# A change to a kernel

A Trainium2 kernel in Tile for eight cores. Each change is traced through the code before it is run; then its result is given, and at the end why.

## The inputs

From the reference program:

~~~python
kernel_name = 'mk_seq_postln_d1_jaxref_r8_49c361'
_drawn_inputs = setup_float32
def setup_float32(seed: int=0):
    np.random.seed(seed)
    _w = jnp.asarray
    def _L0_attn_setup():
        import jax, jax.numpy as jnp
        import numpy as np
        N_HEAD = 16
        N_EMBED = 256
        N_BLOCK = 256
        THETA = 10000.0
        def _rope_cos_sin(n_head, head_dim):
            freqs = THETA ** (-(jnp.arange(0, head_dim, 2, dtype=jnp.float32) / head_dim))
            t = jnp.arange(n_head, dtype=jnp.float32)
            ang = jnp.outer(t, freqs)
            return (jnp.cos(ang)[None, :, None, :], jnp.sin(ang)[None, :, None, :])
        def _apply_rope(x, cos, sin):
            B, H, T, hd = x.shape
            xp = x.reshape(B, H, T, hd // 2, 2)
            a, b = (xp[..., 0], xp[..., 1])
            out = jnp.stack([a * cos - b * sin, a * sin + b * cos], axis=-1)
            return out.reshape(B, H, T, hd)
        key = jax.random.key(0)
        ks = jax.random.split(key, 5)
        E = N_EMBED
        x = jax.random.normal(ks[0], (2, 256, E), dtype=jnp.float32)
        s = 1.0 / np.sqrt(E)
        w_attn = jax.random.normal(ks[1], (E, 3 * E), dtype=jnp.float32) * s
        b_attn = jnp.zeros((3 * E,), dtype=jnp.float32)
        w_proj = jax.random.normal(ks[2], (E, E), dtype=jnp.float32) * s
        b_proj = jnp.zeros((E,), dtype=jnp.float32)
        return {'x': x, 'w_attn': w_attn, 'b_attn': b_attn, 'w_proj': w_proj, 'b_proj': b_proj}
    _L0_attn_in = _L0_attn_setup()
    def _L0_ffn_setup():
        import jax, jax.numpy as jnp
        import numpy as np
        D_MODEL = 256
        FFN = 512
        N_EXPERTS = 8
        TOP_K = 2
        key = jax.random.key(0)
        k1, k2, k3, k4 = jax.random.split(key, 4)
        scale = 0.02
        hidden_states = jax.random.normal(k1, (4, 128, D_MODEL), dtype=jnp.float32)
        router_w = jax.random.normal(k2, (N_EXPERTS, D_MODEL), dtype=jnp.float32) * scale
        ws = jax.random.normal(k3, (N_EXPERTS, 2 * FFN, D_MODEL), dtype=jnp.float32) * scale
        w2s = jax.random.normal(k4, (N_EXPERTS, D_MODEL, FFN), dtype=jnp.float32) * scale
        return {'hidden_states': hidden_states, 'router_w': router_w, 'ws': ws, 'w2s': w2s}
    _L0_ffn_in = _L0_ffn_setup()
    _d = {'L0_attn_x': _L0_attn_in['x'], 'L0_attn_w_attn': _L0_attn_in['w_attn'], 'L0_attn_b_attn': _L0_attn_in['b_attn'], 'L0_attn_w_proj': _L0_attn_in['w_proj'], 'L0_attn_b_proj': _L0_attn_in['b_proj'], 'L0_ffn_router_w': _L0_ffn_in['router_w'], 'L0_ffn_ws': _L0_ffn_in['ws'], 'L0_ffn_w2s': _L0_ffn_in['w2s']}
    _x0 = _d['L0_attn_x']
    _d['L0_attn_x'] = jax.random.normal(jax.random.fold_in(jax.random.key(0), 1), (4, 512, 256), dtype=_x0.dtype)
    del _x0
    return _d
def setup_float32(seed=0):
    import zlib
    import numpy as np
    out = dict(_drawn_inputs(seed))
    spreads = {'L0_attn_b_attn': (0.0, 0.751), 'L0_attn_b_proj': (0.0, 0.1)}
    factors = {'L0_ffn_router_w': 3.812, 'L0_ffn_ws': 3.319, 'L0_ffn_w2s': 3.322}
    for name, (base, spread) in spreads.items():
        noise = np.random.default_rng([zlib.crc32(name.encode()), seed]).standard_normal(out[name].shape)
        drawn = base * np.exp(spread * noise) if base else spread * noise
        out[name] = jnp.asarray(drawn.astype(out[name].dtype))
    for name, factor in factors.items():
        out[name] = (out[name] * factor).astype(out[name].dtype)
    return out
def setup_inputs():
    return {k: jnp.asarray(v).astype(jnp.bfloat16) for k, v in setup_float32(0).items()}
~~~

## The kernel

This version passes the check below. Parts that the changes do not touch are left out, as marked.

~~~python
from contextlib import ExitStack
import concourse.bass as bass
from concourse import mybir
BF = mybir.dt.bfloat16
FH = mybir.dt.float16
F32 = mybir.dt.float32
U32 = mybir.dt.uint32
I32 = mybir.dt.int32
ALU = mybir.AluOpType
AX = mybir.AxisListType
ACTF = mybir.ActivationFunctionType
NEG = -1.0e30
EPS = 1e-5
LIM2 = 75.0 * 75.0
H, HD, E, D, T, CAP = 16, 16, 8, 256, 512, 64
# ... lines 16 to 27 left out
class Banks:
    def __init__(self, pool, banks):
        self.pool, self.banks, self.n = pool, banks, 0
    def tile(self, shape, dtype, name, tag=None):
        bank = self.banks[self.n % len(self.banks)]
        self.n += 1
        return self.pool.tile(shape, dtype, name=f"{name}_b{bank}_{self.n}", offset=2048 * bank)
def safe_path(nc, ins, pools, g, res):
    const, work, psS, psM, psO = pools
    x, w_attn, b_attn = ins["L0_attn_x"], ins["L0_attn_w_attn"], ins["L0_attn_b_attn"]
    id_b, ones, brow, wp, rw_sb = g["id_b"], g["ones"], g["brow"], g["wp"], g["rw_sb"]
    wsT, w2T, mhalf, wa = g["wsT"], g["w2T"], g["mhalf"], g["wa"]
    x_sb = const.tile([128, 4, D], BF, name="x_sb")
    h_sp = g["h_sp"]
    for pos, blk in enumerate((h_sp, 1 - h_sp, 3 - h_sp, 2 + h_sp)):
# ... lines 43 to 81 left out
    h_v = g["h_v"]
# ... lines 83 to 92 left out
    xT = const.tile([128, 2, T], BF, name="xT_s")
    for pos in range(4):
        p = psM.tile([128, 2, 128], BF, name="pm", tag="pm")
        for k in range(2):
            nc.tensor.transpose(p[:, k, :], x_sb[:, pos, k * 128:(k + 1) * 128], id_b[:])
        nc.vector.tensor_copy(xT[:, :, pos * 128:(pos + 1) * 128], p[:])
    kT = const.tile([128, 4, T], BF, name="kT_s")
    qT = const.tile([128, 4, 2, 128], BF, name="qT_s")
    xq = xT[:].rearrange("p k (s two t) -> p k s two t", s=2, two=2)
    for c in range(4):
        p = psM.tile([128, T], F32, name="pm", tag="pm")
# ... lines 104 to 106 left out
        nc.vector.tensor_copy(kT[:, c, :], p[:])
# ... lines 108 to 112 left out
    v = const.tile([128, 4, H, 17], BF, name="v_s")
    nc.vector.memset(v[:], 16.0)
    for pos in range(4):
        p = psM.tile([128, H, HD], F32, name="pm", tag="pm")
        for k in range(2):
            nc.tensor.matmul(p[:], xT[:, k, pos * 128:(pos + 1) * 128], wa[:, k, 2 * D:3 * D],
                             start=k == 0, stop=False)
        nc.tensor.matmul(p[:], ones[:], brow[:, 2 * D:3 * D], start=False, stop=True)
        nc.vector.tensor_copy(v[:, pos, :, 0:HD], p[:])
    def attention(s):
        n = 2 * (s + 1)
        diag = 2 * s
        negm = work.tile([128, H, 32], BF, name="negm", tag="negm")
        nc.vector.memset(negm[:], 0.0)
        qa = work.tile([128, 4, 128], BF, name="qa", tag="qa")
        o = psO.tile([128, H, 17], F32, name="po", tag="po")
        for c in range(4):
            for half in range(2):
                p = psS.tile([128, 2, 512], F32, name="ps", tag="ps")
                for jj in range(2):
                    r = slice(32 * (2 * half + jj), 32 * (2 * half + jj) + 32)
                    nc.tensor.matmul(p[:, jj, 0:n * 128], qT[r, c, s, :], kT[r, c, 0:n * 128],
# ... lines 135 to 139 left out
                nc.vector.tensor_reduce(negm[:, hh:hh + 2, 16:17], p[:, :, 0:n * 128], axis=AX.X,
# ... lines 141 to 143 left out
            nc.vector.tensor_tensor(qa[:, c, :], p[:], qT[:, c, s, :], op=ALU.add)
        for c in range(4):
            for half in range(2):
                p = psS.tile([128, 2, 512], F32, name="ps", tag="ps")
                for b in range(n):
                    for jj in range(2):
                        r = slice(32 * (2 * half + jj), 32 * (2 * half + jj) + 32)
                        nc.tensor.matmul(p[:, jj, b * 128:(b + 1) * 128], kT[r, c, b * 128:(b + 1) * 128],
                                         qa[r, c, :], start=True, stop=True)
                hh = 4 * c + 2 * half
                pT = work.tile([128, 2, 4, 128], BF, name="pT_s", tag="pT_s")
                nc.scalar.activation(pT[:, :, 0:n, :].rearrange("p h b q -> p h (b q)"), p[:, :, 0:n * 128], ACTF.Exp)
                nc.gpsimd.affine_select(out=pT[:, :, diag, :], in_=pT[:, :, diag, :],
                                        pattern=[[0, 2], [1, 128]], base=0, channel_multiplier=-1,
                                        compare_op=ALU.is_ge, fill=0.0)
                for jj in range(2):
                    for b in range(n):
                        nc.tensor.matmul(o[:, hh + jj, :], pT[:, jj, b, :], v[:, b, hh + jj, :],
                                         start=b == 0, stop=b == n - 1)
        rec = work.tile([128, H, 1], F32, name="rec_s", tag="rec_s")
        nc.vector.reciprocal(rec[:], o[:, :, 16:17])
        on = work.tile([128, H, HD], BF, name="on_s", tag="on_s")
        nc.vector.tensor_tensor(on[:], o[:, :, 0:HD], rec[:].to_broadcast([128, H, HD]), op=ALU.mult)
        oT = work.tile([128, 2, 128], BF, name="oT_s", tag="oT_s")
# ... lines 168 to 173 left out
        nc.tensor.matmul(y[:], ones[:], brow[:, 3 * D:4 * D], start=False, stop=False)
# ... lines 175 to 179 left out
    comb = const.tile([128, 2, E], F32, name="comb_s")
    acc = const.tile([128, 2, D], F32, name="acc_s")
    def post(s, y):
        layernorm(nc, work, x2[:, s, :], y[:], mhalf)
# ... lines 184 to 186 left out
        x2f = work.tile([128, 2, 128], F32, name="x2f_s", tag="x2f_s")
        nc.vector.tensor_copy(x2T[:, :, s, :], p[:])
        nc.vector.tensor_copy(x2f[:], p[:])
        lg = psM.tile([128, E], F32, name="pm", tag="pm")
        for k in range(2):
            nc.tensor.matmul(lg[:], x2f[:, k, :], rwT[:, k, :], start=k == 0, stop=k == 1)
        ls = work.tile([128, E], F32, name="ls_s", tag="ls_s")
        nc.vector.tensor_copy(ls[:], lg[:])
        top = work.tile([128, 8], F32, name="top_s", tag="top_s")
        idx = work.tile([128, 8], U32, name="idx_s", tag="idx_s")
        idf = work.tile([128, 2], F32, name="idf_s", tag="idf_s")
        nc.vector.max_with_indices(top[:], idx[:], ls[:])
        nc.vector.tensor_copy(idf[:], idx[:, 0:2])
        dl = work.tile([128, 1], F32, name="dl_s", tag="dl_s")
        w = work.tile([128, 2], F32, name="w_s", tag="w_s")
        nc.vector.tensor_tensor(dl[:], top[:, 0:1], top[:, 1:2], op=ALU.subtract)
        nc.scalar.activation(dl[:], dl[:], ACTF.Tanh, scale=0.5)
        nc.vector.tensor_scalar(w[:, 0:1], dl[:], 0.5, 0.5, op0=ALU.mult, op1=ALU.add)
        nc.vector.tensor_scalar(w[:, 1:2], dl[:], -0.5, 0.5, op0=ALU.mult, op1=ALU.add)
        c2 = work.tile([128, E], F32, name="c2_s", tag="c2_s")
        nc.vector.tensor_scalar(comb[:, s, :], iota8[:], idf[:, 0:1], w[:, 0:1], op0=ALU.is_equal, op1=ALU.mult)
        nc.vector.tensor_scalar(c2[:], iota8[:], idf[:, 1:2], w[:, 1:2], op0=ALU.is_equal, op1=ALU.mult)
        nc.vector.tensor_tensor(comb[:, s, :], comb[:, s, :], c2[:], op=ALU.add)
    def moe(e, s):
        p = psS.tile([128, 2, 4, 128], F32, name="ps", tag="ps")
        for gu in range(2):
            for i in range(4):
                for k in range(2):
                    nc.tensor.matmul(p[:, gu, i, :], wsT(e, k, 4 * gu + i),
                                     x2T[:, k, s, :], start=k == 0, stop=k == 1)
        sg = work.tile([128, 4, 128], BF, name="sg_s", tag="sg_s")
        nc.scalar.activation(sg[:], p[:, 0], ACTF.Silu)
        hT = work.tile([128, 4, 128], BF, name="hT_s", tag="hT_s")
        nc.vector.tensor_tensor(hT[:], p[:, 1], sg[:], op=ALU.mult)
        y = psO.tile([128, D], F32, name="po", tag="po")
        for i in range(4):
            nc.tensor.matmul(y[:], hT[:, i, :], w2T(e, i), start=i == 0, stop=i == 3)
        prev = x2[:, s, :] if e == 0 else acc[:, s, :]
        nc.vector.scalar_tensor_tensor(acc[:, s, :], y[:], comb[:, s, e:e + 1], prev, op0=ALU.mult, op1=ALU.add)
    for s in range(2):
        post(s, attention(s))
    for s in range(2):
        for e in range(E):
            moe(e, s)
    for s in range(2):
        layernorm(nc, work, res[:, s, :], acc[:, s, :], mhalf)
def kernel(tc, ins, outs):
# ... lines 234 to 239 left out
    with ExitStack() as st:
        const = st.enter_context(tc.sbuf_pool(name="const", bufs=1))
        work = st.enter_context(tc.sbuf_pool(name="work", bufs=2))
        big = st.enter_context(tc.sbuf_pool(name="big", bufs=4))
        psum = st.enter_context(tc.psum_pool(name="psum", bufs=1))
        st.enter_context(tc.manual_schedule())
        def bank(b, shape, dtype, name):
            return psum.tile(shape, dtype, name=name, offset=2048 * b)
        x_nat = const.tile([128, 4, D], BF, name="x_nat")
        nc.sync.dma_start(out=x_nat[:], in_=x[0].rearrange("(n p) d -> p n d", p=128))
# ... lines 250 to 253 left out
        rw_sb = const.tile([E, D], BF, name="rw_sb")
        nc.sync.dma_start(out=rw_sb[:], in_=rw[:, :])
# ... lines 256 to 262 left out
        bp = const.tile([128, 1, D], BF, name="bp")
        nc.scalar.dma_start(out=bv[:, 0], in_=b_attn[2 * D:3 * D].partition_broadcast(128))
        nc.scalar.dma_start(out=bp[:, 0], in_=b_proj[:].partition_broadcast(128))
# ... lines 266 to 274 left out
        warm = const.tile([128, 512], BF, name="warm")
        nc.vector.memset(warm[:], 0.0)
# ... lines 277 to 280 left out
        ind2 = ind[:].rearrange("p a b -> p (a b)")
        mhalf = const.tile([128, 1], F32, name="mhalf")
        nc.vector.memset(mhalf[:], -0.5)
        h_v = nc.vector.snap(nc.vector.partition_id() % 2)
        ones = const.tile([128, 128], BF, name="ones")
        nc.vector.memset(ones[:], 1.0)
        tri = const.tile([128, 128], BF, name="tri")
        nc.vector.memset(tri[:], 1.0)
        v = const.tile([128, 5, H, 17], FH, name="v")
# ... lines 290 to 292 left out
        nc.vector.memset(lim[:, 0:8], float(CAP) + 0.5)
        nc.vector.memset(lim[:, 8:10], -127.5)
        nc.vector.memset(lim[:, 10:11], 256.5)
        tiny = const.tile([128, 1], F32, name="tiny")
        nc.scalar.activation(tiny[:], mhalf[:], ACTF.Exp)
        nc.gpsimd.affine_select(out=id_b[:], in_=id_b[:], pattern=[[-1, 128]], base=0,
                                channel_multiplier=1, compare_op=ALU.is_equal, fill=0.0)
        par_i = const.tile([128, 1], I32, name="par_i")
        nc.gpsimd.iota(par_i[:], pattern=[[0, 1]], base=0, channel_multiplier=1)
        nc.gpsimd.affine_select(out=ind[:], in_=ind[:], pattern=[[-16, 8], [0, 16]], base=0,
                                channel_multiplier=1, compare_op=ALU.is_ge, fill=0.0)
        nc.gpsimd.affine_select(out=ind[:], in_=ind[:], pattern=[[16, 8], [0, 16]], base=15,
                                channel_multiplier=-1, compare_op=ALU.is_ge, fill=0.0)
        id_h = const.tile([128, 128], FH, name="id_h")
        nc.gpsimd.tensor_copy(id_h[:], id_b[:])
        nc.gpsimd.affine_select(out=tri[:], in_=tri[:], pattern=[[1, 128]], base=-1,
                                channel_multiplier=-1, compare_op=ALU.is_ge, fill=0.0)
        iom = const.tile([128, CAP], BF, name="iom")
        nc.gpsimd.iota(iom[:], pattern=[[1, CAP]], base=-128, channel_multiplier=0,
                       allow_small_or_imprecise_dtypes=True)
        brx = const.tile([128, 2, E], FH, name="brx")
        nc.gpsimd.memset(brx[:], 0.0)
        wpx = const.tile([128, 2, D + E], FH, name="wpx")
        nc.gpsimd.tensor_copy(wpx[:, :, 0:D], wp[:])
        d0 = bank(0, [128, 512], F32, "d0")
        for i in range(7):
            nc.tensor.matmul(d0[:], warm[:, 0:128], warm[:], start=True, stop=True)
        meo = const.tile([128, 2], F32, name="meo")
        nc.vector.tensor_scalar(par_i[:], par_i[:], 16, None, op0=ALU.bitwise_and)
        nc.vector.tensor_scalar(meo[:, 0:1], par_i[:], 8, None, op0=ALU.is_lt)
        nc.vector.tensor_scalar(meo[:, 1:2], par_i[:], 8, None, op0=ALU.is_gt)
        xT = const.tile([128, 2, T], BF, name="xT")
        px = [bank(6 + i, [128, 2, 2, 128], BF, f"px{i}") for i in range(2)]
        for n in range(4):
            for k in range(2):
                nc.tensor.transpose(px[n // 2][:, n % 2, k, :], x_nat[:, n, k * 128:(k + 1) * 128], id_b[:])
        for pos, blk in enumerate((h_v, 1 - h_v, 1 - h_v, h_v)):
            src = px[pos // 2][:, bass.ds(blk, 1)].rearrange("p o k t -> p (o k) t")
# ... lines 331 to 355 stand in the diff
                    nc.tensor.matmul(pq[s][:, c, :], wa[:, k, 128 * c:128 * (c + 1)],
                                     xT[:, k, 256 * s:256 * s + 128], start=k == 0, stop=False)
                nc.tensor.matmul(pq[s][:, c, :], brow[:, 128 * c:128 * (c + 1)], ones[:], start=False, stop=True)
        def k_proj(c):
            for k in range(2):
                nc.tensor.matmul(pk[c][:], wa[:, k, D + 128 * c:D + 128 * (c + 1)], xT[:, k, :],
                                 start=k == 0, stop=k == 1)
        def v_proj(pv, half):
            for i in range(2):
                pos = 2 * half + i
                for k in range(2):
                    nc.tensor.matmul(pv[:, i], xT[:, k, pos * 128:(pos + 1) * 128], wa[:, k, 2 * D:3 * D],
                                     start=k == 0, stop=k == 1)
        def v_out(pv, half):
            nc.vector.tensor_tensor(v[:, 2 * half:2 * half + 2, :, 0:HD], pv[:],
                                    bv[:].rearrange("p o (h d) -> p o h d", h=H).to_broadcast([128, 2, H, HD]),
                                    op=ALU.add)
        def bound(s):
# ... lines 374 to 385 stand in the diff
            t, kap, qap, dests, diag, s = rounds[r_no]
            p = bank(2 * (r_no % 2), [128, 2, 2, 2, 128], F32, f"ps{r_no}")
            for c in range(2):
                for jj in range(2):
                    r = slice(32 * (2 * t + jj), 32 * (2 * t + jj) + 32)
# ... lines 391 to 399 stand in the diff
                                        channel_multiplier=-1, compare_op=ALU.is_ge, fill=0.0)
            return pT
        def pv_acc(r_no, pT):
            t, kap, qap, dests, diag, _ = rounds[r_no]
            for c in range(2):
                for jj in range(2):
                    for e in range(2):
                        hh = 8 * c + 4 * t + 2 * jj + e
                        for s, vap in dests:
                            nc.tensor.matmul(o[s][:, hh, :], pT[:, jj, c, e, :], vap[:, hh, :],
                                             start=not begun[s], stop=True, skip_group_check=True)
                            begun[s] = True
        def q_of(s):
            return lambda r, c: qz[r, s, c]
        def k_of(pos):
            return lambda r, c: kT[r, c, pos * 128:(pos + 1) * 128]
        kvar = const.tile([128, 2, 128], FH, name="kvar")
        qvar = const.tile([128, 1, 512], FH, name="qvar")
        qvar4 = qvar[:].rearrange("p o (c e t) -> p (o c) e t", c=2, e=2)
# ... lines 419 to 475 stand in the diff
        x2h = [const.tile([128, D], FH, name=f"x2h{s}") for s in range(2)]
        frow = const.tile([1, 2, 11], F32, name="frow")
        xg = [const.tile([128, 2, E, CAP], FH, name=f"xg{s}") for s in range(2)]
        wT = [const.tile([128, 4, 128], FH, name=f"wT{s}") for s in range(2)]
        sel = [const.tile([128, E, CAP], BF, name=f"sel{s}") for s in range(2)]
        sw = [const.tile([128, E, CAP], FH, name=f"sw{s}") for s in range(2)]
        on = [const.tile([128, H, HD], FH, name=f"on{s}") for s in range(2)]
        top = [const.tile([128, 8], F32, name=f"top{s}") for s in range(2)]
        rs = [const.tile([128, 1], F32, name=f"rs{s}") for s in range(2)]
        dl = [const.tile([128, 1], F32, name=f"dl{s}") for s in range(2)]
        m1 = [const.tile([128, E], F32, name=f"m1{s}") for s in range(2)]
# ... lines 487 to 499 stand in the diff
            nc.vector.tensor_copy(rwcT[:], p[:])
        def r3():
            p = bank(4, [128, 2], F32, "pbp")
            for j in range(2):
                nc.tensor.matmul(p[:, j:j + 1], brow[:, 3 * D + 128 * j:3 * D + 128 * (j + 1)], ones[:, 0:1],
                                 start=True, stop=True)
            nc.vector.tensor_copy(bpT[:], p[:])
            p = bank(5, [128, 2, E], F32, "pwx")
            for k in range(2):
                for g in range(2):
                    for j in range(2):
                        nc.tensor.matmul(p[:, k, :], wpT[:, j, k * 128:(k + 1) * 128], rwcT[:, g, j, :],
                                         start=g + j == 0, stop=g + j == 2)
            nc.vector.tensor_copy(wpx[:, :, D:D + E], p[:])
        def r4():
            p = bank(4, [1, E], F32, "pbx")
# ... lines 516 to 519 left out
            nc.vector.tensor_tensor(brx[0:1, 1, :], p[:], brx[0:1, 0, :], op=ALU.subtract)
        def y_pre(s, b):
            y[s] = bank(b, [128, D + E], F32, f"y{s}")
            nc.tensor.matmul(y[s][:, 0:D], id_h[:], xb[:, s, :], start=True, stop=True)
            for g in range(2):
                for k in range(2):
                    nc.tensor.matmul(y[s][:, D:D + E], xT[:, k, 256 * s:256 * s + 128], rwcT[:, g, k, :],
                                     start=False, stop=True, skip_group_check=True)
                nc.tensor.matmul(y[s][:, D:D + E], ones[:], brx[:, g, :], start=False, stop=True,
                                 skip_group_check=True)
        def c1_norm(s):
            rec = work.tile([128, H, 1], F32, name="rec", tag="rec")
            nc.vector.reciprocal(rec[:], o[s][:, :, 16:17])
            nc.vector.tensor_tensor(on[s][:], o[s][:, :, 0:HD], rec[:].to_broadcast([128, H, HD]), op=ALU.mult)
        def c2_transpose(s, b):
            p = bank(b, [128, 2, 128], FH, f"po{s}")
            for k in range(2):
                nc.tensor.transpose(p[:, k, :], on[s][:, 8 * k:8 * k + 8, :], id_h[:])
            oT[s] = work.tile([128, 2, 128], FH, name="oT", tag="oT")
            nc.vector.tensor_copy(oT[s][:], p[:])
        def c3_proj(s):
# ... lines 541 to 551 stand in the diff
            rk = bank(b, [128, E], F32, f"rk{s}")
            nc.tensor.matmul(rk[:], tri[:], mx[s][:, 0:8], start=True, stop=True)
            pos = work.tile([128, E], BF, name="pos", tag="pos")
            nc.vector.scalar_tensor_tensor(pos[:], mx[s][:, 0:8], -128.0, rk[:], op0=ALU.mult, op1=ALU.add)
            for hf in range(2):
                es = slice(4 * hf, 4 * hf + 4)
                nc.vector.tensor_tensor(sel[s][:, es], pos[:, es].unsqueeze(2).to_broadcast([128, 4, CAP]),
                                        iom[:].unsqueeze(1).to_broadcast([128, 4, CAP]), op=ALU.is_equal)
            nc.vector.tensor_scalar(x2h[s][:], y[s][:, 0:D], mv[s][:, 0:1], rs[s][:], op0=ALU.subtract, op1=ALU.mult)
# ... lines 561 to 578 stand in the diff
            nc.vector.tensor_scalar(cw1[:], m1[s][:], th[:], None, op0=ALU.mult)
            cw = work.tile([128, E], FH, name="cw", tag="cw")
            nc.vector.scalar_tensor_tensor(cw[:], mx[s][:, 0:8], wl[:], cw1[:], op0=ALU.mult, op1=ALU.add)
            nc.gpsimd.tensor_tensor(sw[s][:], sel[s][:], cw[:].unsqueeze(2).to_broadcast([128, E, CAP]), op=ALU.mult)
        def c7_flag(s, b):
            cn = bank(b, [1, 10], F32, f"cn{s}")
            nc.tensor.matmul(cn[:], ones[:, 0:1], mx[s][:], start=True, stop=True)
            nc.vector.tensor_copy(frow[:, s, 0:8], cn[:, 0:8])
            nc.vector.tensor_scalar(frow[:, s, 8:10], cn[:, 8:10], -1.0, None, op0=ALU.mult)
            nc.vector.tensor_reduce(frow[:, s, 10:11], cn[:, 0:8], axis=AX.X, op=ALU.add)
        def c8_weights(s, b):
            p = bank(b, [128, 4, 128], FH, f"pw{s}")
            for q in range(4):
                nc.tensor.transpose(p[:, q, :], sw[s][:, 2 * q:2 * q + 2, :], id_h[:])
            nc.scalar.copy(wT[s][:], p[:])
        hTs, pes = {}, {}
        def gu(s, e, b):
            p = bank(b, [128, 2, 4, CAP], F32, f"pe{s}{e}")
            for g in range(2):
                for i in range(4):
                    for k in range(2):
# ... lines 600 to 624 stand in the diff
        pTs = {}
        def fill(n):
            for _ in range(n):
                nc.tensor.matmul(o[1][:], warm[:, 0:128], warm[:, 0:H * 17], start=False, stop=True,
                                 skip_group_check=True)
        def step(r, mid=None):
            pTs[r] = ex(r, ps[r])
            if r + 2 < len(rounds):
                ps[r + 2] = qk(r + 2)
            if mid:
                mid()
            if r and rounds[r - 1][4]:
                pv_acc(r - 1, pTs[r - 1])
# ... lines 638 to 715 stand in the diff
        combine(1, 3, accB)
        flag = nc.values_load(bad[0:1, 0:1], min_val=0, max_val=1)
        h_sp = nc.sync.snap(nc.sync.partition_id() % 2)
        with tc.If(flag > 0, preferred_fallthrough_block=False):
# ... lines 720 to 726 stand in the diff
        ov = out[:, :, :].rearrange("b (k p) f -> k p b f", p=128)
        with tc.collective(replica_groups=[list(range(8))], shared_outs=[a[:] for a in allo], sems=2) as cc:
            for s in range(2):
                if s == 1:
                    layernorm(nc, work, fin[1][:], accB[:], mhalf)
                cc.remote_dma_broadcast_einops(allo[s][:], fin[s][:], remote_sem=cc.sems[s], repeat="R p f -> S p R f")
            for s in range(2):
                cc.wait_inc(cc.sems[s], 16, acquire=[allo[s][:]])
        for s in range(2):
            av = allo[s][:].rearrange("p (b h) f -> h p b f", h=2)
            for hh in range(2):
                blk = hh if s == 0 else 3 - hh
                (nc.sync if s == 0 or hh == 0 else nc.scalar).dma_start(out=ov[blk], in_=av[hh])
~~~

## The check

Each version is built for the chip and then run in the instruction-level simulator with its race detector on. The run must end, and the outputs must be finite and agree with the reference within bounds. A version can fail by a data race, a semaphore race, a deadlock, NaN or inf, wrong values, a read of memory that it has not written, or a refusal by the build. The simulator fills memory that was never written with NaN and refuses most reads of bytes that still belong to an earlier tile. Tile gives a tile its slot at its first write; tiles of one tag take their slots in the order in which the code first writes them, while other ready work may be reordered; a deadlock over slots is found when the kernel is built. The race detector takes semaphore waits and drains, with what follows from them, as order. Queue order serves between TensorE's matmuls and transposes, except in the row-tile case below; on another engine it does not order a compute instruction's write after an earlier compute instruction's read, whatever the distance. It also counts as data races, when nothing orders them, two engines on one PSUM bank and 32-partition quadrant, reads included; two matmuls from different row tiles of one tiling mode into one bank and quadrant; and two Pool instructions in which different Q7 cores both read or both write the same 16 partitions, the cores being counted from each operand's start partition. A wait on an engine's compute instruction covers its earlier compute instructions. Most reads of SBUF or PSUM bytes last written under another tensor's name are refused, padding included.

## Change 1, to the kernel above

~~~diff
--- before.py
+++ after.py
@@ -331,25 +331,27 @@
             nc.vector.tensor_copy(xT[:, :, pos * 128:(pos + 1) * 128], src)
         rst = const.tile([E, 6], F32, name="rst")
         rmv = const.tile([E, 2], F32, name="rmv")
-        nc.vector.bn_stats(rst[:], rw_sb[:])
-        nc.vector.bn_aggr(rmv[:], rst[:])
         rwc = const.tile([E, 2, D], FH, name="rwc")
         rwf = const.tile([E, D], F32, name="rwf")
-        nc.gpsimd.tensor_scalar(rwf[:], rw_sb[:], rmv[:, 0:1], None, op0=ALU.subtract)
-        nc.gpsimd.tensor_copy(rwc[:, 0, :], rwf[:])
-        nc.gpsimd.tensor_tensor(rwc[:, 1, :], rwf[:], rwc[:, 0, :], op=ALU.subtract)
+        def r0():
+            nc.vector.bn_stats(rst[:], rw_sb[:])
+            nc.vector.bn_aggr(rmv[:], rst[:])
+            nc.gpsimd.tensor_scalar(rwf[:], rw_sb[:], rmv[:, 0:1], None, op0=ALU.subtract)
+            nc.gpsimd.tensor_copy(rwc[:, 0, :], rwf[:])
+            nc.gpsimd.tensor_tensor(rwc[:, 1, :], rwf[:], rwc[:, 0, :], op=ALU.subtract)
         mx = [const.tile([128, 10], BF, name=f"mx{s}") for s in range(2)]
         qz = const.tile([128, 2, 2, 2, 128], FH, name="qz")
         kT = const.tile([128, 2, T], FH, name="kT")
         sqk = const.tile([128, 2, T], BF, name="sqk")
         km2 = const.tile([128, 2], F32, name="km2")
         qm2 = const.tile([128, 2, 2], F32, name="qm2")
-        pq = [bank(4, [128, 2, 128], F32, "pq0"), bank(7, [128, 2, 128], F32, "pq1")]
-        pqn = [bank(5, [128, 2, 128], F32, "pqn0"), bank(6, [128, 2, 128], F32, "pqn1")]
-        pk = [bank(0, [128, T], F32, "pk0"), bank(2, [128, T], F32, "pk1")]
-        pkn = [bank(1, [128, T], F32, "pkn0"), bank(3, [128, T], F32, "pkn1")]
+        pq = [bank(0, [128, 2, 128], F32, "pq0"), bank(4, [128, 2, 128], F32, "pq1")]
+        pqn = [bank(1, [128, 2, 128], F32, "pqn0"), bank(5, [128, 2, 128], F32, "pqn1")]
+        pk = [bank(6, [128, T], F32, "pk0"), bank(7, [128, T], F32, "pk1")]
+        pkn = [bank(2, [128, T], F32, "pkn0"), bank(3, [128, T], F32, "pkn1")]
         sqq = [const.tile([128, 2, 128], BF, name=f"sqq{s}") for s in range(2)]
-        sc = const.tile([128, 2], F32, name="sc")
+        sc = const.tile([128, 1], F32, name="sc")
+        ok = const.tile([128, 2], F32, name="ok")
         def q_proj(s):
             for c in range(2):
                 for k in range(2):
@@ -374,12 +376,6 @@
             for c in range(2):
                 nc.vector.tensor_scalar(mx[s][:, 8 + c:9 + c], km2[:, c:c + 1], qm2[:, s, c:c + 1], LIM2,
                                         op0=ALU.mult, op1=ALU.is_le)
-        def scale(s, b):
-            cnt = bank(b, [128, 1], F32, f"cnt{s}")
-            terms = [(i, c) for i in range(s + 1) for c in range(2)]
-            for n, (i, c) in enumerate(terms):
-                nc.tensor.matmul(cnt[:], ones[:], mx[i][:, 8 + c:9 + c], start=n == 0, stop=n == len(terms) - 1)
-            nc.vector.tensor_scalar(sc[:, s:s + 1], cnt[:], 256.0 * (s + 1) - 0.5, None, op0=ALU.is_gt)
         rounds = []
         begun = [False, False]
         def qk(r_no):
@@ -391,9 +387,8 @@
                     nc.tensor.matmul(p[:, jj, c], kap(r, c), qap(r, c), start=True, stop=True)
             return p
         def ex(r_no, p):
-            s = rounds[r_no][5]
             pT = big.tile([128, 2, 2, 2, 128], BF, name="pT", tag="pT")
-            nc.scalar.activation(pT[:], p[:], ACTF.Exp, scale=sc[:, s:s + 1])
+            nc.scalar.activation(pT[:], p[:], ACTF.Exp, scale=sc[:] if rounds[r_no][5] else 1.0)
             if rounds[r_no][4]:
                 pf = pT[:].rearrange("p a b e q -> p (a b e) q")
                 nc.gpsimd.affine_select(out=pf, in_=pf, pattern=[[0, 8], [1, 128]], base=0,
@@ -419,57 +414,65 @@
         vvar = const.tile([128, 2, H * 17], FH, name="vvar")
         vvar4 = vvar[:].rearrange("p s (h d) -> p s h d", h=H)
         var = [(t, lambda r, c: kvar[r, c], lambda r, c: qvar4[r, c],
-                [(0, vvar4[:, 0]), (1, vvar4[:, 1])], False, 1) for t in range(2)]
-        dgB = [(t, k_of(2), q_of(1), [(1, v[:, 2])], True, 1) for t in range(2)]
+                [(0, vvar4[:, 0]), (1, vvar4[:, 1])], False, False) for t in range(2)]
+        dgB = [(t, k_of(2), q_of(1), [(1, v[:, 2])], True, False) for t in range(2)]
         for t in range(2):
-            rounds.append((t, k_of(0), q_of(0), [(0, v[:, 0])], True, 0))
-        rounds += [dgB[0], var[0], var[1], dgB[1]]
+            rounds.append((t, k_of(0), q_of(0), [(0, v[:, 0])], True, True))
+        rounds += var + dgB
         for t in range(2):
             for pos in (0, 1):
-                rounds.append((t, k_of(pos), q_of(1), [(1, v[:, pos])], False, 1))
+                rounds.append((t, k_of(pos), q_of(1), [(1, v[:, pos])], False, False))
+        def q_sq(s):
+            nc.scalar.activation(sqq[s][:], pq[s][:], ACTF.Square)
+        q_proj(0)
+        q_sq(0)
+        q_proj(1)
+        q_sq(1)
         k_proj(0)
         nc.scalar.activation(sqk[:, 0, :], pk[0][:], ACTF.Square)
         k_proj(1)
         nc.scalar.activation(sqk[:, 1, :], pk[1][:], ACTF.Square)
-        q_proj(0)
-        nc.scalar.activation(sqq[0][:], pq[0][:], ACTF.Square)
-        nc.tensor.matmul(pkn[0][:], ind2, sqk[:, 0, :], start=True, stop=True)
-        nc.vector.tensor_reduce(km2[:, 0:1], pkn[0][:], axis=AX.X, op=ALU.max)
-        q_proj(1)
-        nc.tensor.matmul(pkn[1][:], ind2, sqk[:, 1, :], start=True, stop=True)
-        nc.vector.tensor_reduce(km2[:, 1:2], pkn[1][:], axis=AX.X, op=ALU.max)
-        nc.tensor.matmul(pqn[0][:], ind2, sqq[0][:], start=True, stop=True)
-        nc.vector.tensor_reduce(qm2[:, 0], pqn[0][:], axis=AX.X, op=ALU.max)
+        r0()
+        for s in range(2):
+            nc.tensor.matmul(pqn[s][:], ind2, sqq[s][:], start=True, stop=True)
+            nc.vector.tensor_reduce(qm2[:, s], pqn[s][:], axis=AX.X, op=ALU.max)
+        for c in range(2):
+            nc.tensor.matmul(pkn[c][:], ind2, sqk[:, c, :], start=True, stop=True)
+            nc.vector.tensor_reduce(km2[:, c:c + 1], pkn[c][:], axis=AX.X, op=ALU.max)
         for e in range(2):
             nc.scalar.activation(qz[:, 0, :, e, :], pq[0][:], ACTF.Copy, scale=meo[:, e:e + 1])
+        for ts in (slice(0, 128), slice(128, T)):
+            for c in range(2):
+                nc.scalar.copy(kT[:, c, ts], pk[c][:, ts])
+        pv0 = bank(5, [128, 2, H, HD], F32, "pv0")
+        v_proj(pv0, 0)
+        ps = {0: qk(0)}
+        bound(0)
+        cnt = bank(2, [128, 1], F32, "cnt")
         for c in range(2):
-            nc.scalar.copy(kT[:, c, :], pk[c][:])
-        nc.scalar.activation(sqq[1][:], pq[1][:], ACTF.Square)
-        pv0 = bank(4, [128, 2, H, HD], F32, "pv0")
-        v_proj(pv0, 0)
-        bound(0)
-        scale(0, 5)
-        ps = {0: qk(0)}
+            nc.tensor.matmul(cnt[:], ones[:], mx[0][:, 8 + c:9 + c], start=c == 0, stop=c == 1)
+        bound(1)
+        nc.vector.tensor_scalar(sc[:], cnt[:], 255.5, None, op0=ALU.is_gt)
+        nc.vector.tensor_copy(ok[:], mx[1][:, 8:10])
+        for c in range(2):
+            nc.vector.scalar_tensor_tensor(qz[:, 1, c], pq[1][:, c, :].unsqueeze(1).to_broadcast([128, 2, 128]),
+                                           ok[:, c:c + 1], meo[:].unsqueeze(2).to_broadcast([128, 2, 128]),
+                                           op0=ALU.mult, op1=ALU.mult)
         ps[1] = qk(1)
-        nc.vector.tensor_tensor(qz[:, 1], pq[1][:].unsqueeze(2).to_broadcast([128, 2, 2, 128]),
-                                meo[:].unsqueeze(1).unsqueeze(3).to_broadcast([128, 2, 2, 128]), op=ALU.mult)
-        nc.tensor.matmul(pqn[1][:], ind2, sqq[1][:], start=True, stop=True)
-        nc.vector.tensor_reduce(qm2[:, 1], pqn[1][:], axis=AX.X, op=ALU.max)
-        bound(1)
-        pv1 = bank(5, [128, 2, H, HD], F32, "pv1")
+        nc.vector.tensor_copy(qvar[:], qz[:].rearrange("p s c e t -> p s (c e t)")[:, bass.ds(1 - h_v, 1), :])
+        nc.vector.tensor_copy(kvar[:], kT[:, :, bass.ds((3 - 2 * h_v) * 128, 128)])
+        pv1 = bank(4, [128, 2, H, HD], F32, "pv1")
         v_proj(pv1, 1)
-        scale(1, 6)
         o = [bank(6 + s, [128, H, 17], F32, f"o{s}") for s in range(2)]
         v_out(pv0, 0)
-        nc.vector.tensor_copy(qvar[:], qz[:].rearrange("p s c e t -> p s (c e t)")[:, bass.ds(1 - h_v, 1), :])
-        nc.vector.tensor_copy(kvar[:], kT[:, :, bass.ds((3 - 2 * h_v) * 128, 128)])
         v_out(pv1, 1)
         vf = v[:].rearrange("p n h d -> p n (h d)")
         nc.vector.tensor_copy(vvar[:, 0:1, :], vf[:, bass.ds(4 - 3 * h_v, 1), :])
         nc.vector.tensor_copy(vvar[:, 1:2, :], vf[:, bass.ds(3 + h_v, 1), :])
         xb = const.tile([128, 2, D], FH, name="xb")
-        for s, blk in enumerate((h_v, 3 - h_v)):
-            nc.vector.tensor_tensor(xb[:, s:s + 1, :], x_nat[:, bass.ds(blk, 1), :], bp[:], op=ALU.add)
+        def x_own():
+            for s, blk in enumerate((h_v, 3 - h_v)):
+                nc.vector.tensor_tensor(xb[:, s:s + 1, :], x_nat[:, bass.ds(blk, 1), :], bp[:], op=ALU.add)
         rwcT = const.tile([128, 2, 2, E], FH, name="rwcT")
         wpT = const.tile([128, 2, D], BF, name="wpT")
         bpT = const.tile([128, 2], BF, name="bpT")
@@ -487,13 +490,13 @@
         mv = [const.tile([128, 2], F32, name=f"mv{s}") for s in range(2)]
         y, oT = [None, None], [None, None]
         def r1():
-            p = bank(4, [128, 2, D], BF, "pwp")
+            p = bank(5, [128, 2, D], BF, "pwp")
             for k in range(2):
                 for j in range(2):
                     nc.tensor.transpose(p[:, j, k * 128:(k + 1) * 128], wp[:, k, j * 128:(j + 1) * 128], id_b[:])
             nc.vector.tensor_copy(wpT[:], p[:])
         def r2():
-            p = bank(5, [128, 2, 2, E], FH, "prw")
+            p = bank(4, [128, 2, 2, E], FH, "prw")
             for g in range(2):
                 for k in range(2):
                     nc.tensor.transpose(p[:, g, k, :], rwc[:, g, k * 128:(k + 1) * 128], id_h[0:E, 0:E])
@@ -541,11 +544,11 @@
             for k in range(2):
                 nc.tensor.matmul(y[s][:], oT[s][:, k, :], wpx[:, k, :], start=False, stop=True, skip_group_check=True)
             lg = y[s][:, D:D + E]
-            nc.vector.max(top[s][:], lg)
-            nc.vector.tensor_scalar(mx[s][:, 0:8], lg, top[s][:, 1:2], None, op0=ALU.is_ge)
             stats = work.tile([128, 6], F32, name="stats", tag="stats")
             nc.vector.bn_stats(stats[:], y[s][:, 0:D])
+            nc.vector.max(top[s][:], lg)
             nc.vector.bn_aggr(mv[s][:], stats[:])
+            nc.vector.tensor_scalar(mx[s][:, 0:8], lg, top[s][:, 1:2], None, op0=ALU.is_ge)
             nc.vector.tensor_scalar(rs[s][:], mv[s][:, 1:2], EPS, None, op0=ALU.add)
             nc.gpsimd.tensor_tensor(rs[s][:], rs[s][:], mhalf[:], op=ALU.pow)
         def c4_select(s, b):
@@ -561,18 +564,24 @@
             nc.vector.tensor_scalar(m1[s][:], y[s][:, D:D + E], top[s][:, 0:1], None, op0=ALU.is_ge)
             nc.vector.scalar_tensor_tensor(dl[s][:], top[s][:, 0:1], top[s][:, 1:2], rs[s][:],
                                            op0=ALU.subtract, op1=ALU.mult)
+        pgs = {}
         def c5_gather(s, hf, b):
             es = slice(4 * hf, 4 * hf + 4)
             pg = bank(b, [128, 2, 4, CAP], F32, f"pg{s}{hf}")
             for k in range(2):
                 nc.tensor.matmul(pg[:, k], x2h[s][:, k * 128:(k + 1) * 128], sel[s][:, es], start=True, stop=True)
+            pgs[s, hf] = pg
+        def c5_copy(s, hf):
+            es = slice(4 * hf, 4 * hf + 4)
             if hf == 0:
-                nc.vector.tensor_copy(xg[s][:, :, es], pg[:])
+                nc.vector.tensor_copy(xg[s][:, :, es], pgs[s, hf][:])
             else:
-                nc.scalar.copy(xg[s][:, :, es], pg[:])
+                nc.scalar.copy(xg[s][:, :, es], pgs[s, hf][:])
+        ths = [const.tile([128, 1], F32, name=f"th{s}") for s in range(2)]
+        def c6_tanh(s):
+            nc.scalar.activation(ths[s][:], dl[s][:], ACTF.Tanh, scale=0.5)
         def c6_weights(s):
-            th = work.tile([128, 1], F32, name="th", tag="th")
-            nc.scalar.activation(th[:], dl[s][:], ACTF.Tanh, scale=0.5)
+            th = ths[s]
             wl = work.tile([128, 1], F32, name="wl", tag="wl")
             nc.vector.tensor_scalar(wl[:], th[:], -0.5, 0.5, op0=ALU.mult, op1=ALU.add)
             cw1 = work.tile([128, E], F32, name="cw1", tag="cw1")
@@ -600,25 +609,30 @@
                         nc.tensor.matmul(p[:, g, i, :], wsT(e, k, 4 * g + i), xg[s][:, k, e, :],
                                          start=k == 0, stop=k == 1)
             pes[s, e] = p
-        def act(s, e):
-            p = pes[s, e]
-            sg = work.tile([128, 4, CAP], BF, name="sg", tag="sg", bufs=4)
-            nc.scalar.activation(sg[:], p[:, 0], ACTF.Silu)
-            hT = work.tile([128, 4, CAP], BF, name="hT", tag="hT", bufs=6)
-            nc.vector.tensor_tensor(hT[:], p[:, 1], sg[:], op=ALU.mult)
+        sgs = {}
+        def si(s, e):
+            sg = work.tile([128, 4, CAP], BF, name="sg", tag="sg", bufs=6)
+            nc.scalar.activation(sg[:], pes[s, e][:, 0], ACTF.Silu)
+            sgs[s, e] = sg
+        def hm(s, e):
+            hT = work.tile([128, 4, CAP], BF, name="hT", tag="hT", bufs=8)
+            nc.vector.tensor_tensor(hT[:], pes[s, e][:, 1], sgs[s, e][:], op=ALU.mult)
             hTs[s, e] = hT
         def expert(s, e, b):
             gu(s, e, b)
-            act(s, e)
-        yss = {}
+            si(s, e)
+            hm(s, e)
+        yss, yes = {}, {}
         def w2(s, q, b):
             ye = bank(b, [128, D], F32, f"ye{s}{q}")
             for i in range(4):
                 for e in range(2):
                     nc.tensor.matmul(ye[64 * e:64 * e + 64, :], hTs[s, 2 * q + e][:, i, :], w2T(2 * q + e, i),
                                      start=i == 0, stop=i == 3)
+            yes[s, q] = ye
+        def ysc(s, q):
             ys = work.tile([128, D], BF, name="ys", tag="ys", bufs=3)
-            nc.scalar.copy(ys[:], ye[:])
+            nc.scalar.copy(ys[:], yes[s, q][:])
             yss[s, q] = ys
         def combine(s, q, acc):
             nc.tensor.matmul(acc[:], wT[s][:, q, :], yss[s, q][:], start=False, stop=True, skip_group_check=True)
@@ -638,78 +652,130 @@
             if not rounds[r][4]:
                 pv_acc(r, pTs[r])
         step(0)
+        fill(1)
+        step(1)
         r1()
-        step(1)
         r2()
+        fill(1)
         step(2)
         r3()
         step(3)
         r4()
+        x_own()
         step(4)
-        y_pre(0, 4)
-        step(5)
+        y_pre(0, 5)
         c1_norm(0)
-        c2_transpose(0, 5)
+        c2_transpose(0, 4)
+        step(5, lambda: c3_proj(0))
         step(6)
-        c3_proj(0)
-        step(7, lambda: c4_select(0, 5))
+        c4_select(0, 4)
+        fill(1)
+        step(7)
+        fill(1)
         step(8)
+        fill(1)
         c5_gather(0, 0, 6)
-        c5_gather(0, 1, 5)
+        c5_copy(0, 0)
+        c5_gather(0, 1, 4)
         step(9)
-        y_pre(1, 4)
+        c6_tanh(0)
+        nc.scalar.activation(tiny[:], mhalf[:], ACTF.Silu)
+        c5_copy(0, 1)
+        y_pre(1, 5)
+        c1_norm(1)
+        gu(0, 0, 0)
+        c2_transpose(1, 7)
+        gu(0, 1, 1)
+        si(0, 0)
+        si(0, 1)
         c6_weights(0)
-        accA = bank(5, [128, D], F32, "accA")
+        c3_proj(1)
+        hm(0, 0)
+        gu(0, 2, 2)
+        si(0, 2)
+        c4_select(1, 7)
+        hm(0, 1)
+        gu(0, 3, 0)
+        si(0, 3)
+        w2(0, 0, 3)
+        ysc(0, 0)
+        c8_weights(0, 6)
+        hm(0, 2)
+        gu(0, 4, 1)
+        c5_gather(1, 0, 7)
+        c5_copy(1, 0)
+        c5_gather(1, 1, 5)
+        c5_copy(1, 1)
+        si(0, 4)
+        c6_tanh(1)
+        hm(0, 3)
+        gu(0, 5, 2)
+        si(0, 5)
+        accA = bank(4, [128, D], F32, "accA")
         nc.tensor.matmul(accA[:], id_h[:], x2h[0][:], start=True, stop=True)
-        expert(0, 0, 0)
-        c1_norm(1)
-        expert(0, 1, 1)
-        c2_transpose(1, 7)
-        expert(0, 2, 2)
-        c3_proj(1)
-        expert(0, 3, 0)
-        c4_select(1, 7)
-        w2(0, 0, 3)
-        c8_weights(0, 6)
-        gu(0, 4, 1)
         w2(0, 1, 3)
-        c5_gather(1, 0, 7)
-        c5_gather(1, 1, 4)
-        act(0, 4)
-        expert(0, 5, 2)
+        ysc(0, 1)
+        hm(0, 4)
         combine(0, 0, accA)
+        gu(1, 0, 0)
+        si(1, 0)
+        c6_weights(1)
+        hm(0, 5)
         combine(0, 1, accA)
-        c6_weights(1)
-        accB = bank(4, [128, D], F32, "accB")
+        gu(1, 1, 1)
+        si(1, 1)
+        hm(1, 0)
+        w2(0, 2, 6)
+        ysc(0, 2)
+        gu(1, 2, 2)
+        si(1, 2)
+        hm(1, 1)
+        c8_weights(1, 3)
+        accB = bank(5, [128, D], F32, "accB")
         nc.tensor.matmul(accB[:], id_h[:], x2h[1][:], start=True, stop=True)
-        expert(1, 0, 0)
-        w2(0, 2, 3)
-        expert(1, 1, 1)
+        gu(1, 3, 0)
+        si(1, 3)
+        hm(1, 2)
+        combine(0, 2, accA)
+        w2(1, 0, 6)
+        ysc(1, 0)
         c7_flag(0, 7)
         c7_flag(1, 7)
         over = const.tile([1, 2, 11], F32, name="over")
         nc.vector.tensor_tensor(over[:], frow[:], lim[:].unsqueeze(1).to_broadcast([1, 2, 11]), op=ALU.is_gt)
         bad = const.tile([1, 1], I32, name="bad")
         nc.vector.tensor_reduce(bad[:], over[:], axis=AX.XY, op=ALU.max)
-        expert(1, 2, 2)
-        combine(0, 2, accA)
-        c8_weights(1, 6)
-        w2(1, 0, 3)
-        expert(1, 3, 0)
-        expert(1, 4, 1)
+        gu(0, 6, 1)
+        si(0, 6)
+        hm(1, 3)
         combine(1, 0, accB)
+        gu(0, 7, 2)
+        si(0, 7)
+        hm(0, 6)
         w2(1, 1, 3)
-        expert(1, 5, 2)
-        expert(0, 6, 0)
+        ysc(1, 1)
+        gu(1, 4, 0)
+        si(1, 4)
+        hm(0, 7)
         combine(1, 1, accB)
+        gu(1, 5, 1)
+        si(1, 5)
+        hm(1, 4)
+        w2(0, 3, 6)
+        ysc(0, 3)
+        hm(1, 5)
+        gu(1, 6, 2)
+        si(1, 6)
+        combine(0, 3, accA)
+        hm(1, 6)
+        gu(1, 7, 0)
+        si(1, 7)
         w2(1, 2, 3)
-        expert(0, 7, 1)
-        expert(1, 6, 2)
+        ysc(1, 2)
+        hm(1, 7)
         combine(1, 2, accB)
-        w2(0, 3, 3)
-        expert(1, 7, 0)
-        combine(0, 3, accA)
         w2(1, 3, 7)
+        ysc(1, 3)
         fin = [const.tile([128, D], BF, name=f"fin{s}") for s in range(2)]
         allo = [const.tile([128, 8, D], BF, name=f"allo{s}") for s in range(2)]
         layernorm(nc, work, fin[0][:], accA[:], mhalf)
@@ -720,7 +786,7 @@
             res = const.tile([128, 2, D], FH, name="res")
             g = dict(id_b=id_b, ones=ones, brow=brow, wp=wp, rw_sb=rw_sb, wsT=wsT, w2T=w2T, mhalf=mhalf, wa=wa,
                      h_sp=h_sp, h_v=h_v)
-            pools = (const, work, Banks(psum, (0, 2)), Banks(psum, (6, 7)), Banks(psum, (5,)))
+            pools = (const, work, Banks(psum, (0, 2)), Banks(psum, (6, 7)), Banks(psum, (4,)))
             safe_path(nc, ins, pools, g, res)
             nc.vector.tensor_copy(fin[0][:], res[:, 0, :])
             nc.vector.tensor_copy(accB[:], res[:, 1, :])
~~~

### Trace

1. The diff, hunk by hunk.
- `r0()` now wraps the router centring. `pq`, `pqn`, `pk`, `pkn` move to banks 0/4, 1/5, 6/7, 2/3. `sc` shrinks to [128,1], and `ok` [128,2] F32 is new.
- `scale` is removed. `ex` uses `sc` only where `rounds[r][5]` is true, else 1.0.
- Rounds become diagonal 0,1; var 2,3; `dgB` 4,5; plain 6 to 9. The prologue is reordered: `cnt` in bank 2, `pv0` in 5, `pv1` in 4, and `ok` folded into `qz[:, 1]`. `xb` moves into `x_own()`.
- `r1`/`r2` swap banks 5/4. Statistics are reordered in `c3_proj`.
- Gather, tanh, silu, multiply and ys copy are split. `sg` goes to 6 bufs and `hT` to 8.
- The main schedule is rewritten with `fill(1)` calls. The fallback's `psO` moves to bank 4.

2. Prologue banks. `pq0` follows `d0` in bank 0; `pk0`/`pk1` follow `px0`/`px1`, read by the `xT` copies. `pv0` takes bank 5 after `qm2[:, 1]` is reduced from `pqn1`. `qk(0)` covers banks 0-1 (4096 bytes) after the last `pq0` read (the `qz[:, 0]` copies) and the `pqn0` reduce. `cnt` takes bank 2 after `km2[:, 0]`. `qk(1)` covers 2-3 after `sc` is computed from `cnt` and after the `pkn1` reduce. `pv1` takes bank 4 after both `pq[1]` reads. No old tile is read after its successor's first write.

3. New operands. `ok` is copied from `mx[1][:, 8:10]`, which `bound(1)` has just written. In the `scalar_tensor_tensor`, in0 is PSUM [128,2,128] by broadcast, the scalar is `ok[:, c:c + 1]` F32 in SBUF, in1 is `meo` broadcast, and out is `qz[:, 1, c]` [128,2,128]. One tensor input comes from PSUM, which the Trainium skill's PSUM page allows on VectorE. Shapes agree.

4. Does dropping `sc` from the var rounds change values? When every bound holds, `ok` is 1 and `sc` is 1, since 256 > 255.5, so all scales equal 1. Where a bound fails, the flag row still carries `cn[:, 8:10]` and selects the fallback. On a core whose `qvar` is `qz[:, 0]` the var scores are then ungated, but an actual product beyond exp's range would need far larger scores than these draws suggest. The exact maximum is not computable here.

5. Rounds by hand. Step 0: `ex(0)`, `qk(2)` from `qvar`/`kvar` (both written earlier), and no `pv_acc`. Step 1: `pv_acc(0)` starts `o[0]`. Step 2: `pv_acc(1)`, then `pv_acc(2)`, which starts `o[1]`. Step 3: `pv_acc(3)` ends `o[0]`. Step 6 does `pv_acc(5)`; step 9 ends `o[1]`. `c1_norm(0)` after step 4 and `c1_norm(1)` after step 9 therefore read complete sums.

6. `fill(1)` after step 0 and again before step 2: what does it do? `o[1]` is not begun. The matmul has `start=False`, zero operands, and 272 columns in bank 7. `pk1` earlier set the written bits on all 512 columns there. So the matmul adds 0 to `pk1`'s finite leftovers, under the name `o1`. Tile holds this first write of `o1` until the ACT reads of `pk1` finish, so no race arises. Then `pv_acc(2)` issues `start=not begun[1]`, true, which clears the bits of the whole bank. By the skill's PSUM page the columns written next overwrite, each head once before any addition. Leftovers never reach an output.

7. Is that addition itself a refused read? The old value belongs to `pk1` and the bit is set, so a checker counting accumulation as a read would object. `y_pre`, in the passing code, accumulates with `start=False` into columns D:D+E, but there the bits are clear, so it does not decide the question. The sum is formed inside PSUM by a TensorE write; the printed lines contain no consumer of it. This stays open and is the main risk.

8. Later fills, after `c4_select(0, 4)`, step 7 and step 8, find `o[1]` fully written by rounds 2 and 3 and add zeros. Harmless.

9. Router pieces. `r1` bank 5 follows the `pv0` read; `r2` bank 4 follows `pv1`. `r3` reads `wpT` and `rwcT`, written by then. `x_own()` writes `xb` before `y_pre(0, 5)`. `c2_transpose(0, 4)` follows `pbx`'s reads, and `c4_select(0, 4)` follows the `oT` copy. `y0` in bank 5 is last read in `c4_select(0)`, before `y_pre(1, 5)`.

10. Gather banks. `pg00` takes 6 after `c1_norm(0)`; `pg01` takes 4 after `rk0` and is copied before `accA` takes 4. `pg10` takes 7 after `rk1`; `pg11` takes 5 after `y1`'s last read in `c4_select(1)` and is copied before `accB`.

11. Expert banks rotate 0,1,2. `gu(0,3,0)` follows `hm(0,0)`; `gu(0,4,1)` follows `hm(0,1)`; `gu(1,0,0)` follows `hm(0,3)`; `gu(1,3,0)` follows `hm(1,0)`; `gu(0,6,1)` follows `hm(1,1)`; `gu(1,4,0)` follows `hm(1,3)`; `gu(1,7,0)` follows `hm(1,4)`. Bank 3 runs `ye00`, `ye01`, `pw1`, `ye11`, `ye12`; bank 6 runs `pg00`, `pw0`, `ye02`, `ye10`, `ye03`. Each is copied out before the next write.

12. Tags. `hT` order is 00..05, 10..13, 06, 07, 14..17. The ninth (1,2) needs (0,0), freed by `w2(0,0)`; the thirteenth (1,4) needs (0,4), freed by `w2(0,2)`; the last (1,7) needs (1,1), freed by `w2(1,0)`. For `ys` with 3 bufs, `ysc(1,0)` needs `combine(0,0)`, `ysc(0,3)` needs `combine(0,2)`, and `ysc(1,3)` needs `combine(1,1)`; all are written earlier. `sg` with 6 outlives nothing. No slot cycle appears.

13. Fallback. `psO` in bank 4 reuses `accA`, already read by `layernorm` for `fin[0]`; `accB` in bank 5 is untouched by banks 0-3, 4, 6, 7. Banks 0, 2, 6, 7 hold tiles already read.

14. Weighing. Banks, slots and producers close for the whole new schedule. The riskiest new access is the first `fill(1)`, closed in value by `start=not begun[s]`. If the simulator treats that accumulation as a read of `pk1`'s bytes, the failure would be G. The forecast leans narrowly towards a pass.

Verdict before the run: it passes the check (chance of passing: 56 in 100).

### Result

The version read memory that it had not written, or went out of bounds.

~~~text
concourse.bass_interp.WorkerFailure: Worker process crashed during simulation: 1 (exit code 1), 2 (exit code 1), 3 (exit code 1), 4 (exit code 1), 5 (exit code 1), 6 (exit code 1), 7 (exit code 1), 8 (exit code 1)
Worker 1 raised RuntimeError: Attempt to read data for psum tensor o1_304 (id: 18) accessed memory that's potentially conflicting with
- pk1_221 (line 247, id: 9)
(The other workers' errors are in this exception's `raised`, and on stderr.)
~~~

## Trying a fix

Steps 6 and 7 name it: `fill(1)` adds into unbegun `o[1]`, so tensor o1_304 (id 18) reads pk1_221's bytes (id 9). The first fill must start the bank; then `begun[1]` makes later sums continue from its zeros.

~~~diff
--- before.py
+++ after.py
@@ -640,6 +640,7 @@
         def fill(n):
             for _ in range(n):
-                nc.tensor.matmul(o[1][:], warm[:, 0:128], warm[:, 0:H * 17], start=False, stop=True,
+                nc.tensor.matmul(o[1][:], warm[:, 0:128], warm[:, 0:H * 17], start=not begun[1], stop=True,
                                  skip_group_check=True)
+                begun[1] = True
         def step(r, mid=None):
             pTs[r] = ex(r, ps[r])
~~~

The first fill now clears bank 7's bits and writes zeros to all 272 columns of `o[1]`; the second fill and `pv_acc(2)` then add to o1's own bytes. Every head starts from zero, so values stay as intended. No bank, slot or tile changes. The remaining risk is a second fault behind the early stop, in the rewritten expert schedule or in the values; steps 8 to 13 close the banks and slots. Chance of passing: 86 in 100.

The patched version passed the check.

The run confirms that the other banks, slots and values hold on the paths it executed; the patched version was not run on a chip. The patch cures the fault by removing the read of old bytes, adds no wait and keeps every `fill(1)` call. "The first fill must start the bank" is too strong: by the same rule, taking out the two fills before `pv_acc(2)` would also remove the read, at the price of part of the change, though no run shows it. Nothing tested the `begun[1] = True` line alone.

## Why change 1 failed

The deciding rule is on the Trainium skill's PSUM page: without the start flag, a matmul adds where the written bit is set. Before the change no printed line called `fill`, and the first matmul into `o[1]` was the one in `pv_acc` with `start=not begun[s]`. By the same page a chip's values would survive: zeros join finite leftovers, then `pv_acc(2)` clears the bits and every head is overwritten.

The trace in hindsight. Step 7 went wrong. It asked the right question and then left it: "the printed lines contain no consumer of it. This stays open". It let the lack of a later consumer count as grounds to doubt that the accumulation is a read. The stated check refuses most reads of bytes last written under another tensor's name, and step 6 had already established that the bits were set by `pk1` and that the fill adds. Those two facts point to a refusal.

Step 6's "Leftovers never reach an output" is true, but bears on values and not on the read. Step 7's contrast with `y_pre` pointed the right way: there the bits are clear after the `start=True` matmul on the same bank, so nothing old is read. Step 14 named this failure as G, then leaned the other way. Its claim that banks close for the whole new schedule was false at bank 7. Steps 5, 8 and 12 hold, and the patched version, which changes only `fill`, passes.

To carry over. When a change adds a filler matmul or moves PSUM banks, check whether a tile's first matmul uses `start=False` in a bank whose written bits an earlier tile left set; that accumulation reads the earlier tile's bytes, even if it adds zeros and the sum is later discarded.
